# A change to a kernel

A Trainium2 kernel in raw Bass. Each change is traced through the code before it is run; then its result is given, and at the end why.

## The inputs

From the reference program:

~~~python
kernel_name = 'mk_gnn_resnorm_d4_gnn_r32_19a5b2'
~~~

The reference program's inputs, by name, type and shape:

~~~text
x: float32 [50000, 96]
src: int32 [25000]
dst: int32 [25000]
edge_attr_32: float32 [25000, 32]
L0_gnn_W1: float32 [96, 96]
L0_gnn_b1: float32 [96]
L0_gnn_W2: float32 [96, 96]
L0_gnn_b2: float32 [96]
L2_gnn_W1_msg: float32 [96, 96]
L2_gnn_W1_edge: float32 [32, 96]
L2_gnn_W1_root: float32 [96, 96]
L2_gnn_b1: float32 [96]
L2_gnn_W2_msg: float32 [96, 96]
L2_gnn_W2_edge: float32 [32, 96]
L2_gnn_W2_root: float32 [96, 96]
L2_gnn_b2: float32 [96]
L3_gnn_w2: float32 [2, 96, 96]
L3_gnn_b2: float32 [96]
L3_gnn_w3: float32 [3, 96, 96]
L3_gnn_b3: float32 [96]
L3_gnn_w4: float32 [4, 96, 96]
L3_gnn_b4: float32 [96]
L3_gnn_attn_w: float32 [288, 3]
L3_gnn_attn_b: float32 [3]
L3_gnn_fus_w: float32 [288, 96]
L3_gnn_fus_b: float32 [96]
L3_gnn_bn_gamma: float32 [96]
L3_gnn_bn_beta: float32 [96]
~~~

## The kernel

This version passes the check below. Parts that the changes do not touch are left out, as marked.

~~~python
import concourse.bass as bass
from concourse import mybir
from contextlib import ExitStack
F32 = mybir.dt.float32
F16 = mybir.dt.float16
BF16 = mybir.dt.bfloat16
I32 = mybir.dt.int32
U8 = mybir.dt.uint8
ALU = mybir.AluOpType
ACT = mybir.ActivationFunctionType
AX = mybir.AxisListType
N, E, C, DE = 50000, 25000, 96, 32
P = 128
Q = 4
GRP = P * Q
GROUPS = -(-E // GRP)
TILES = -(-N // GRP)
EP, NP = GROUPS * GRP, TILES * GRP
R = 7
# ... lines 20 to 25 stand in the diff
KEEP = 1.0 - ALPHA
EPS = 1e-5
BIG = 3.0e38
FAR = 1 << 17
IDX = GROUPS * Q
def build(nc, t):
    ctx = ExitStack()
    with ctx:
        sb = lambda n, s, d=F32: ctx.enter_context(nc.sbuf_tensor(n, s, d))
        pb = lambda n: ctx.enter_context(nc.psum_tensor(n, [P, 512], F32))
        sem = lambda n: ctx.enter_context(nc.semaphore(n))
        dram = lambda n, s: nc.dram_tensor(n, s, F32, kind="Internal").ap()
        aug = dram("aug", (NP, TW))
        hop_tab = dram("hop_tab", (NP + 2 * EP, C))
        x2_tab = dram("x2_tab", (NP, C))
        c1_tab = dram("c1_tab", (NP, C))
        x3_tab = dram("x3_tab", (NP, C))
        u3_tab = dram("u3_tab", (NP, C))
# ... lines 44 to 50 stand in the diff
        keep = sb("keep", [P, EP], U8)
        src_i = sb("src_i", [P, IDX], I32)
        dst_i = sb("dst_i", [P, IDX], I32)
        put_i = sb("put_i", [P, IDX], I32)
        hop_i = [sb("hopa_i", [P, IDX], I32), sb("hopb_i", [P, IDX], I32)]
        q_i = sb("q_i", [P, IDX], I32)
        sd_in = sb("sd_in", [P, IDX])
        w_hop = sb("w_hop", [P, IDX])
        w_out = sb("w_out", [P, IDX])
# ... lines 60 to 62 left out
        G = sb("G", [P, R, Q * TW])
        sc = sb("sc", [P, 3, GRP])
        eps_col = sb("eps_col", [P, 1])
        tmp = sb("tmp", [P, 2, QC])
# ... lines 67 to 70 left out
        def carve(at, cols, parts=P):
# ... lines 72 to 74 left out
        ps = ctx.enter_context(nc.psum_tensor("ps", [P, 8, 512], F32))
        bank = [ps[:, b, :] for b in range(8)]
        pin, pout, pmm = bank[0:3], bank[3:6], bank[6:8]
# ... lines 78 to 81 left out
        put = [sem(f"put{j}") for j in range(R)]
# ... lines 83 to 87 left out
        scanned = sem("scanned")
        tout = sem("tout")
        done = sem("done")
        freed = sem("freed")
        keeps = sem("keeps")
        pool_turn = sem("pool_turn")
        wr = [sem(f"wr{j}") for j in range(R)]
        ld = [sem(f"ld{j}") for j in range(R)]
        st = [sem(f"st{j}") for j in range(R)]
        def ge(eng, s, v):
            if isinstance(v, int) and v <= 0:
                return
            eng.wait_ge(s, v)
# ... lines 101 to 103 left out
            def step(self, ins):
                ins.then_inc(self.s, 1)
                self.n += 1
                self.eng.wait_ge(self.s, self.at + self.n)
# ... lines 108 to 112 left out
        def loop(eng, n, body, name=None, steps=0, first=True):
            at = chain_at[name] if name else 0
# ... lines 115 to 128 left out
        def barrier(eng, name):
            k = barriers["n"].get(name, 0) + 1
            barriers["n"][name] = k
            eng.drain().then_inc(bar, 1)
            eng.wait_ge(bar, 5 * k)
        S3, GAP3 = [0, 1, 0, 1, 0, 1, 2], [3, 3, 2, 2, 2, 2, 7]
        S2, GAP2 = [0, 1, 0, 1, 0, 1, 0], [1, 3, 2, 2, 2, 2, 2]
        def rows(tab, i, j, base=0, w=None):
            part = tab[bass.ds(i * (R * GRP) + (j * GRP + base), GRP), :]
            if w is not None:
                part = part[:, w[0]:w[1]]
            return part.rearrange("(p q) c -> p q c", p=P)
        def at(i, j, w, n=None, off=0):
            return bass.ds(i * (R * w) + (j * w + off), n or w)
        def v3(ap, w=C):
            return ap.rearrange("p (q c) -> p q c", c=w)
        def spread(ap):
            return ap.unsqueeze(2).to_broadcast([P, Q, C])
        SUM0, DSTS, HOP1, HOP2, HOPL, MAX1, MAX2, CHEB1, CHEB2, CHEB3 = 0, 1, 2, 3, 17, 18, 19, 20, 21, 22
        ROUNDS = (HOPL - HOP2) // 2
        def scans(k):
            return k if isinstance(k, int) and k <= DSTS else k - 1
        SCATTERS = (SUM0, HOPL, MAX1, MAX2, CHEB3)
# ... lines 152 to 156 left out
        def pipeline(eng, n, stages, name=None, steps=0, peel=True):
            top = max(lag for lag, _ in stages)
            base = chain_at[name] if name else 0
            per = steps
# ... lines 161 to 191 left out
        LD, LD_ALL = bases([("keep", 1, GI), ("gin", 2, TI), ("appnp", 2, TI), ("max1", 1, GI), ("conv1", 2, TI),
                            ("max2", 1, GI), ("conv2", 3, TI), ("cheb3", 1, GI), ("attend", 2, TI), ("norm", 2, TI)])
        ST, ST_ALL = bases([("gin", 2, TI), ("appnp", 1, TI), ("conv1", 1, TI), ("conv2", 2, TI), ("attend", 1, TI),
                            ("norm", 1, TI)])
        WR, WR_ALL = bases([("hops", 1, GI * HOPS), ("cheb1", 2, GI), ("cheb2", 2, GI)])
        PUT, PUT_ALL = bases([(k, Q, GI) for k in SCATTERS])
        def ring(start, cols, n=R, parts=P):
            return [carve(start + s * cols, cols, parts) for s in range(n)], start + n * cols
# ... lines 200 to 231 left out
        late0 = o
        d_x, o = ring(o, QC)
        d_z, o = ring(o, QC)
        d_w, o = ring(o, QC)
        d_t, o = ring(o, GRP, 3)
        d_y, o = ring(o, QC)
        d_s, o = ring(o, 4 * Q)
# ... lines 239 to 268 stand in the diff
            "gin": "summed turned copied mixed1 relued mixed2 used centred squared reduced rooted final",
# ... lines 270 to 283 stand in the diff
        block = ctx.enter_context(nc.Block())
        @block.sync
        def _(sp):
            sp.dma_start(src_i[:, :], t["src"].rearrange("(t p q) -> p t q", p=P, q=Q)).then_inc(setup_ld, 16)
            sp.dma_start(dst_i[:, :], t["dst"][1:EP + 1].rearrange("(t p q) -> p t q", p=P, q=Q)).then_inc(setup_ld, 16)
            sp.dma_start(put_i[:, :], t["dst"][2:EP + 2].rearrange("(t p q) -> p t q", p=P, q=Q)).then_inc(setup_ld, 16)
# ... lines 290 to 293 left out
            def load_dst(i, j, ch):
                ge(sp, keeps, cnt(i, j) - R + 1)
                sp.dma_start(keep_ld[j].bitcast(I32)[0:C, :], t["dst"][bass.ds(i * (R * GRP) + j * GRP, GRP + 1)].partition_broadcast(C)).then_inc(ld[j], 16)
# ... lines 297 to 304 left out
            def dense(ph, loads, stores, per=1):
                def load(i, j, ch):
                    ge(sp, dsem[ph, "used"], per * (cnt(i, j) - R + 1))
                    for dst, src, w in loads:
                        sp.dma_start(v3(dst[j], w), rows(src, i, j)).then_inc(ld[j], 16)
                def store(i, j, ch):
                    ge(sp, dsem[ph, "final"], cnt(i, j) + 1)
                    for src, dst, w in stores:
                        sp.dma_start(rows(dst, i, j), v3(src[j], w)).then_inc(st[j], 16)
                pipeline(sp, TI, [(0, load), (R, store)])
                for j in range(R):
                    sp.wait_ge(st[j], ST[ph] + 16 * len(stores) * TI)
                barrier(sp, "sp")
            dense("gin", [(gin_x, t["x"], C), (gin_z, agg_tab, C)], [(gin_o, hop_tab, C), (gin_a, aug, TW)])
            barrier(sp, "sp")
            def hop_store(k, h, parity):
# ... lines 321 to 329 left out
                sp.sem_inc(table_written, 1)
# ... lines 331 to 336 left out
            sp.dma_start(out_sc_[0], sc_keep_dram).then_inc(one["prep_ld"], 16)
            for n in range(2):
                sp.dma_start(w_mix[n][0:C, :], t[f"conv{n}_msg"]).then_inc(one["prep_ld"], 16)
                sp.dma_start(w_mix[n][C:P, :], t[f"conv{n}_edge"]).then_inc(one["prep_ld"], 16)
                sp.dma_start(w_root[n][0:C, :], t[f"conv{n}_root"]).then_inc(one["prep_ld"], 16)
                sp.dma_start(w_root[n][C:C + 1, :], t[f"conv{n}_b"].rearrange("(o c) -> o c", o=1)).then_inc(one["prep_ld"], 16)
            dense("appnp", [(d_x, hop_tab, C), (d_z, agg_tab, C)], [(d_o, x2_tab, C)])
            for n, (k, ph) in enumerate(((MAX1, "max1"), (MAX2, "max2"))):
# ... lines 345 to 351 stand in the diff
                    sp.wait_ge(one["cleared"], 2)
                pipeline(sp, GI, [(0, load_edges)])
                sp.wait_ge(one["zeroed"], 16 * (TILES + 2 + GROUPS))
                barrier(sp, "sp")
                if n == 0:
# ... lines 357 to 362 stand in the diff
                    sp.dma_start(rows(p_slot, i, j, w=(n * C, n * C + C)), v3(cheb_a[j])).then_inc(wr[j], 16)
                    sp.dma_start(rows(q_tab[n], i, j), v3(cheb_b[j])).then_inc(wr[j], 16)
                with sp.Fori(0, GI) as i:
                    for j in range(R):
                        store_cheb(i, j, None)
                for j in range(R):
# ... lines 369 to 386 stand in the diff
        def _(pl):
            ch = straight(pl, "pool")
            ch.step(nc.gpsimd.memset(ident[:, :], 0.0))
            ch.step(nc.gpsimd.affine_select(out=ident[:, :], in_=ident[:, :], compare_op=ALU.not_equal, fill=1.0,
# ... lines 391 to 397 left out
            pl.sem_inc(one["idents"], 1)
            end_straight(ch, "pool")
            def gather(k, table, w):
                def f(i, j, ch=None):
                    pl.wait_ge(staged, k * GROUPS + cnt(i, j) + 1)
                    pl.sem_inc(pool_turn, 1)
                    for q in range(Q):
                        pl.indirect_dma_start(G[:, j, q * w:q * w + w], None, table,
                                              bass.IndirectOffsetOnAxis(ap=get_st[:, j, q:q + 1], axis=0)).then_inc(got[j], 16)
                return f
            def scatter(k, table, w, src):
                def f(i, j, ch=None):
                    if isinstance(k, int) and k == SUM0:
                        pl.wait_ge(one["zeroed"], 16 * TILES)
# ... lines 412 to 418 stand in the diff
                    for q in range(Q):
                        pl.indirect_dma_start(table, bass.IndirectOffsetOnAxis(ap=put_st[:, j, q:q + 1], axis=0),
                                              src[j][:, q * w:q * w + w], None, bounds_check=NP - 1, oob_is_err=False).then_inc(put[j], 16)
                return f
            def scatter_pass(k, table, w, to, tw, src):
                pipeline(pl, GI, [(0, gather(k, table, w)), (R, scatter(k, to, tw, src))])
                for j in range(R):
                    pl.wait_ge(put[j], PUT[k] + 64 * GI)
                barrier(pl, "pool")
# ... lines 428 to 433 left out
            barrier(pl, "pool")
            barrier(pl, "pool")
            gather_pass(DSTS, aug, TW)
            barrier(pl, "pool")
            gather_pass(HOP1, aug, TW)
            barrier(pl, "pool")
# ... lines 440 to 442 left out
            scatter_pass(HOPL, hop_tab, C, agg_tab, C, out_rows)
            barrier(pl, "pool")
            scatter_pass(MAX1, x2_tab, C, agg_tab, C, out_rows)
# ... lines 446 to 463 stand in the diff
                        pe.wait_ge(before, g + 1)
                    ge(pe, got[j], 64 * (k * GI + i + 1))
# ... lines 466 to 484 stand in the diff
                pe.wait_ge(one["hot"], cnt(i, j) + 1)
                for q in range(Q):
                    row = onehot[q].bitcast(F16).rearrange("p (k n) -> p k n", k=2)
                    for k in range(2):
                        first = isinstance(i, int) and i == 0 and j == 0 and q == 0
                        last = nc.tensor.matmul(pmm[k][0:TILES, :], row[:, k, GRP:GRP + TILES], row[:, k, 0:GRP],
                                                start=first, stop=False, skip_group_check=True)
                last.then_inc(one["histed"], 1)
# ... lines 493 to 503 left out
            for n, d in enumerate((6, 7, 8)):
                for q in range(Q):
                    last = nc.tensor.transpose(bank[3 + n][:, q * TILES:(q + 1) * TILES], deg[d][0:TILES, q::Q], ident[0:TILES, 0:TILES])
            last.then_inc(one["step_pe"], 1)
            barrier(pe, "pe")
            def dturn(ph, src, ready, w=C, k=0):
                def f(i, j, ch):
                    if ready is None:
                        pe.wait_ge(ld[j], LD[ph] + 16 * nload[ph] * (i + 1))
                    else:
                        pe.wait_ge(dsem[ph, ready], cnt(i, j) + 1)
                    ge(pe, dsem[ph, "copied"], cnt(i, j) - GAP3[j] + 1)
                    for q in range(Q):
                        last = nc.tensor.transpose(pin[S3[j]][0:C, q * P:(q + 1) * P], src[j][:, q * C:q * C + C], ident[:, :])
                    last.then_inc(dsem[ph, "turned"], 1)
                return f
            def product(ph, lhs, weights, ready):
                def f(i, j, ch):
                    pe.wait_ge(dsem[ph, ready], cnt(i, j) + 1)
                    ge(pe, dsem[ph, "used"], cnt(i, j) - GAP2[j] + 1)
                    for q in range(Q):
                        last = nc.tensor.matmul(pmm[S2[j]][:, q * C:q * C + C], lhs[S3[j]][0:C + 1, q * P:(q + 1) * P], weights[0:C + 1, :],
                                                start=True, stop=True)
                    last.then_inc(dsem[ph, "mixed2"], 1)
# ... lines 528 to 537 left out
            def scan_pass(k, before=None):
                a, b = turn(k, before=before), turn_back(k)
                with pe.Fori(0, GI) as i:
                    for j in range(R):
                        a(i, j)
                        b(i, j)
# ... lines 544 to 551 left out
            pe.wait_ge(one["prep_ld"], 16 * 10)
            for n, (k, ph) in enumerate(((MAX1, "max1"), (MAX2, "max2"))):
                def mix(i, j, ch):
                    g = n * GROUPS + cnt(i, j)
                    pe.wait_ge(moved, GROUPS + g + 1)
                    pe.wait_ge(ld[j], LD[ph] + 16 * (i + 1))
                    ge(pe, scanned, scans(k) * GROUPS + cnt(i, j) - GAP2[j] + 1)
                    nc.tensor.matmul(pmm[S2[j]][0:C, :], w_mix[n], mix_r[S3[j]][:, :], start=True, stop=True).then_inc(mixed, 1)
                pipeline(pe, GI, [(0, turn(k, extra="max")), (0, mix), (0, turn_back(k))])
                barrier(pe, "pe")
# ... lines 562 to 570 stand in the diff
                    rows_out = C + 1 if kk == 0 else C
                    lhs = wh[0][0:C, (filt_at[n] + m) * (C + 1):(filt_at[n] + m) * (C + 1) + rows_out]
                    nc.tensor.matmul(bank[kk][0:rows_out, col:col + C], lhs, fus[0][0:C, n * C:(n + 1) * C],
                                     start=True, stop=True, skip_group_check=True)
            for kk in range(4):
                who = [n for n, (filt, _) in enumerate(FEATS) if kk in filt]
                rows_out = C + 1 if kk == 0 else C
                for x, n in enumerate(who):
                    s0 = (filt_at[n] + kk) * (C + 1)
                    last = nc.tensor.matmul(bank[4 + kk][0:rows_out, 0:3], wh[0][0:C, s0:s0 + rows_out], att[0][0:C, n * 3:n * 3 + 3],
# ... lines 581 to 613 stand in the diff
                last = nc.tensor.matmul(bank[0][:, n * C:(n + 1) * C], bn_wide[n][0:C, :], ident[0:C, 0:C], start=True, stop=True)
            last.then_inc(one["step_pe"], 1)
            barrier(pe, "pe")
            barrier(pe, "pe")
        @block.scalar
        def _(act):
            def stage(k, idx):
                def f(i, j, ch=None):
                    ge(act, taken, k * GROUPS + cnt(i, j) - R + 1)
                    nc.scalar.copy(get_st[:, j, :], idx[:, at(i, j, Q)]).then_inc(staged, 1)
                return f
            def finish(k, evacuate=True):
                def f(i, j, ch=None):
                    ge(act, put[j], PUT[k] + 64 * i)
                    nc.scalar.copy(put_st[:, j, :], put_i[:, at(i, j, Q)]).then_inc(put_ready, 1)
                    if evacuate:
                        act.wait_ge(tout, scans(k) * GROUPS + cnt(i, j) + 1)
                        nc.scalar.copy(out_r[:, j, :], pout[S3[j]][:, 0:QC]).then_inc(freed, 1)
                return f
# ... lines 633 to 649 left out
            def copied(ph, dst):
                def f(i, j, ch):
                    act.wait_ge(dsem[ph, "turned"], cnt(i, j) + 1)
                    ge(act, dsem[ph, "mixed1" if ph == "gin" else "mixed2"], cnt(i, j) - GAP3[j] + 1)
                    nc.scalar.copy(dst[S3[j]][0:C, :], pin[S3[j]][0:C, :]).then_inc(dsem[ph, "copied"], 1)
                return f
            def squares(ph, src, sq):
                def f(i, j, ch):
                    act.wait_ge(dsem[ph, "centred"], cnt(i, j) + 1)
                    ge(act, dsem[ph, "reduced"], cnt(i, j) - GAP3[j] + 1)
                    nc.scalar.activation(sq[S3[j]], src[j], ACT.Square).then_inc(dsem[ph, "squared"], 1)
                return f
            def roots(ph, s):
                def f(i, j, ch):
                    act.wait_ge(dsem[ph, "reduced"], cnt(i, j) + 1)
                    nc.scalar.activation(s[j][:, 3 * Q:4 * Q], s[j][:, 2 * Q:3 * Q], ACT.Sqrt, bias=eps_col[:, :], scale=1.0 / C).then_inc(dsem[ph, "rooted"], 1)
# ... lines 666 to 685 left out
            for n, k in enumerate((MAX1, MAX2)):
                pipeline(act, GI, [(0, stage(k, src_i)), (R, finish(k))])
                barrier(act, "act")
                ph = f"conv{n + 1}"
# ... lines 690 to 712 stand in the diff
            barrier(act, "act")
            pipeline(act, TI, [(0, squares("norm", d_y, d_sq)), (1, roots("norm", d_s))])
            barrier(act, "act")
        @block.vector
        def _(dve):
# ... lines 718 to 741 left out
            def keep_flags(i, j, ch):
                dve.wait_ge(ld[j], LD["keep"] + 16 * (i + 1))
                row = keep_ld[j].bitcast(I32)
                V.tensor_tensor(keep[0:C, at(i, j, GRP)], row[0:C, 1:GRP + 1], row[0:C, 0:GRP], ALU.is_equal).then_inc(keeps, 1)
            def onehots(i, j, ch):
                ge(dve, one["histed"], cnt(i, j))
                for q in range(Q):
                    row = onehot[q].bitcast(F16).rearrange("p (k n) -> p k n", k=2)
                    for n in range(2):
# ... lines 751 to 764 stand in the diff
                    if isinstance(k, int) and k == SUM0:
                        dve.wait_ge(keeps, cnt(i, j) + 1)
                    ge(dve, tout, g - GAP3[j] + 1)
                    ge(dve, scanned, g)
                    V.tensor_tensor_scan(sc[0:C, S3[j], :], m, src, sc[0:C, S3[j - 1], GRP - 1:GRP], *ops).then_inc(scanned, 1)
                return f
# ... lines 771 to 797 left out
            for n in range(3):
                last = V.tensor_copy(node_sc[:, n, :].rearrange("p (t q) -> p q t", q=Q),
# ... lines 800 to 808 left out
                def f(i, j, ch):
                    dve.wait_ge(dsem[ph, "squared"], cnt(i, j) + 1)
                    V.tensor_reduce(s[j][:, 2 * Q:3 * Q], v3(sq[S3[j]]), AX.X, ALU.add).then_inc(dsem[ph, "reduced"], 1)
                return f
            def scaled(ph, y, s, ch, i, j, out, nst):
# ... lines 814 to 849 left out
            def hop(k, h, old, last=False):
                sc_f = scan(k)
# ... lines 852 to 901 left out
                def f(i, j, ch):
                    scaled(ph, d_y, d_s, ch, i, j, d_o, nst).then_inc(dsem[ph, "final"], 1)
# ... lines 904 to 916 left out
            for n, k in enumerate((MAX1, MAX2)):
# ... lines 918 to 925 left out
                def conv_res(i, j, ch):
                    dve.wait_ge(dsem[ph, "mixed2"], cnt(i, j) + 1)
                    dve.wait_ge(ld[j], LD[ph] + 16 * nload[ph] * (i + 1))
                    if n:
# ... lines 930 to 932 left out
                        V.tensor_tensor(a, a, d_w[j], ALU.add).then_inc(dsem[ph, "used"], 1)
                        dve.wait_ge(dsem[ph, "used"], cnt(i, j) + 1)
                        centre(ph, d_y, d_s, ch, j, None)
                    else:
                        V.tensor_tensor(d_y[j], pmm[S2[j]][:, 0:QC], d_z[j], ALU.add).then_inc(dsem[ph, "used"], 1)
                        dve.wait_ge(dsem[ph, "used"], cnt(i, j) + 1)
                        ge(dve, st[j], ST[ph] + 16 * i)
                        V.scalar_tensor_tensor(d_o[j], d_y[j], 0.01, d_y[j], ALU.mult, ALU.max).then_inc(dsem[ph, "final"], 1)
                def conv_out(i, j, ch):
                    ch.step(scaled(ph, d_y, d_s, ch, i, j, d_o, 2))
                    V.tensor_tensor(v3(d_u[j]), v3(d_o[j]), spread(out_sc_[0][:, at(i, j, Q)]), ALU.mult).then_inc(dsem[ph, "final"], 1)
                if n:
                    pipeline(dve, TI, [(1, conv_res), (2, reduce(ph, d_sq, d_s)), (3, conv_out)], "dve", steps=R * 6)
# ... lines 946 to 982 stand in the diff
            V.tensor_scalar(H(0, 1), W(0, 1), -1.0, None, ALU.mult)
            V.tensor_tensor(H(1, 0), W(1, 0), W(1, 2), ALU.subtract)
            V.tensor_scalar(H(1, 1), W(1, 1), -1.0, None, ALU.mult)
# ... lines 986 to 990 left out
            for n in range(3):
                c = filt_at[n] * (C + 1) + C
                last = V.tensor_copy(wh[0][0:C, c:c + 1], wb[0][0:C, n:n + 1])
            ch.step(last)
            dve.sem_inc(one["step_dve"], 1)
            dve.wait_ge(one["step_pe"], 3)
            for kk in range(4):
                kr = C + 1 if kk == 0 else C
                V.tensor_copy(w_feat[kk][0:kr, LOGIT:LOGIT + 3], bank[4 + kk][0:kr, 0:3])
# ... lines 1000 to 1036 stand in the diff
            ch.step(V.bn_stats(stats[0][0:C, (TILES - 1) * 6:TILES * 6], pmm[S2[R - 1]][0:C, :].rearrange("c (q p) -> c q p", q=Q)[:, :, 0:real]))
            end_straight(ch, "dve")
            barrier(dve, "dve")
            ch = straight(dve, "dve")
            b_ = bn[0][0:C, :]
            ch.step(V.bn_aggr(b_[:, 0:2], stats[0][0:C, :]))
            dve.sem_inc(one["step_dve"], 1)
# ... lines 1044 to 1067 left out
def kernel(**inp):
# ... lines 1069 to 1080 left out
    arrays = {
        "x": padded(a["x"], NP, 0),
        "src": padded(a["src"], EP, N),
        "dst": padded(a["dst"], EP + 1, N, front=(-1,)),
        "edge_t": np.ascontiguousarray(padded(a["edge_attr_32"], EP, 0).T),
        "gin_w1": a["L0_gnn_W1"], "gin_b1": a["L0_gnn_b1"], "gin_w2": a["L0_gnn_W2"], "gin_b2": a["L0_gnn_b2"],
# ... lines 1087 to 1095 stand in the diff
        for part, name in (("msg", "_msg"), ("edge", "_edge"), ("root", "_root")):
            arrays[f"conv{n}_{part}"] = a[f"L2_gnn_W{n + 1}{name}"]
        arrays[f"conv{n}_b"] = a[f"L2_gnn_b{n + 1}"]
    arrays = {k: np.ascontiguousarray(v) for k, v in arrays.items()}
# ... lines 1100 to 1108 left out
~~~

## The check

Each version is built for the chip and then run in the instruction-level simulator with its race detector on. The run must end, and the outputs must be finite and agree with the reference within bounds. A version can fail by a data race, a semaphore race, a deadlock, NaN or inf, wrong values, a read of memory that it has not written, or a refusal by the build. The simulator fills memory that was never written with NaN and refuses most reads of bytes that still belong to an earlier tile.

## Change 1, to the kernel above

~~~diff
--- before.py
+++ after.py
@@ -20,6 +20,7 @@
 GI, TI = GROUPS // R, TILES // R
 assert GI * R == GROUPS and TI * R == TILES
 QC = Q * C
+FW = 3 * C + 3
 TW = 100
 HOPS = 16
 ALPHA = 0.1
@@ -44,7 +45,7 @@
         agg_tab = dram("agg_tab", (NP, C))
         q_tab = [dram("q1_tab", (EP + GRP, C)), dram("q2_tab", (EP + GRP, C))]
         p_slot = dram("p_slot", (EP, 2 * C))
-        p_tab = dram("p_tab", (NP, 3 * C))
+        f_tab = dram("f_tab", (NP, FW))
         h_tab = dram("h_tab", (NP, C))
         sc_keep_dram = dram("out_sc_keep", (P, TILES * Q))
         ident = sb("ident", [P, P])
@@ -239,30 +240,33 @@
         d_sq, o = ring(o, QC, 3)
         d_o, o = ring(o, QC)
         d_u, o = ring(o, QC)
-        zeros2, _ = ring(late0, 2 * Q * 3 * C, 1)
+        zeros2, _ = ring(late0, 2 * Q * FW, 1)
         o = late0
-        w_feat, o = ring(o, 291, 4)
+        w_feat, o = ring(o, FW, 4)
+        bn, o = ring(o, 16, 1)
+        late1 = o
         cheb_a, o = ring(o, QC)
         cheb_b, o = ring(o, QC)
-        cheb_p, o = ring(o, 3 * QC)
-        o = late0 + 4 * 291
+        cheb_p, o = ring(o, 3 * QC, 3)
+        cheb_t, o = ring(o, GRP, 6)
+        cheb_f, o = ring(o, Q * FW)
+        o = late1
         a_x, o = ring(o, QC)
-        a_p, o = ring(o, 3 * QC)
-        a_t, o = ring(o, GRP, 12)
+        a_f, o = ring(o, Q * FW)
+        a_t, o = ring(o, GRP, 3)
         a_h, o = ring(o, QC)
         a_s, o = ring(o, 8 * Q)
         stats, o = ring(o, TILES * 6, 1)
-        fus_b, o = ring(o, C, 1)
-        bn, o = ring(o, 16, 1)
-        bn_wide, o = ring(o, P, 2)
+        assert o < late1 + 20000
+        bn_wide, o = ring(late1 + 20000, P, 2)
         bn_row, o = ring(o, 2 * C, 1)
-        o = late0 + 4 * 291
+        o = late1
         wt, o = ring(o, 9 * C, 1)
         wh, o = ring(o, 9 * (C + 1), 1)
         wb, o = ring(o, 3, 1)
         att, o = ring(o, 9, 1)
         fus, o = ring(o, 3 * C, 1)
-        att_b, o = ring(o, 3, 1)
+        att_b, o = ring(o, FW, 1)
         FEATS = [((0, 1), 195), ((0, 1, 2), 99), ((0, 1, 2, 3), 0)]
         LOGIT, WIDE, filt_at = C, [291, 291, 195, 99], [0, 2, 5]
         dsem = {(ph, n): sem(f"{ph}_{n}") for ph, ns in {
@@ -270,14 +274,21 @@
             "appnp": "used centred squared reduced rooted final",
             "conv1": "turned copied mixed2 used final",
             "conv2": "turned copied mixed2 used centred squared reduced rooted final",
-            "attend": "turned copied mixed2 topped raised used turned2 final",
+            "attend": "turned copied mixed2 topped raised summed scaled shared used turned2 final",
             "norm": "used centred squared reduced rooted final"}.items() for n in ns.split()}
         one = {n: sem(n) for n in "idents hot histed cleared puts zeroed step_pe step_dve step_act prep_ld ones_set".split()}
         table_written = sem("table_written")
+        fturned = sem("fturned")
+        fcopied = sem("fcopied")
+        fmixed = sem("fmixed")
+        thirds = sem("thirds")
+        fread = sem("fread")
         outdone = sem("outdone")
         put_ready = sem("put_ready")
         KU = {SUM0: 0, HOPL: 1, MAX1: 2, MAX2: 3, CHEB3: 4}
-        OUTD = {HOPL: 0, CHEB3: GROUPS}
+        OUTD = (HOPL, CHEB3)
+        FBANK, FGAP = [4, 5, 4], [1, 3, 2]
+        FCREDIT = 4 * 2
         nload = {"gin": 2, "conv1": 2, "conv2": 3}
         def cnt(i, j):
             return i * R + j
@@ -345,7 +356,7 @@
                 def load_edges(i, j, ch):
                     ge(sp, mixed, n * GROUPS + cnt(i, j) - GAP3[j] + 1)
                     if n == 0:
-                        part = p_tab[bass.ds(i * (2 * R * GRP) + 2 * j * GRP, 2 * GRP), :].rearrange("(p q) c -> p (q c)", p=P)
+                        part = f_tab[bass.ds(i * (2 * R * GRP) + 2 * j * GRP, 2 * GRP), :].rearrange("(p q) c -> p (q c)", p=P)
                         sp.dma_start(part, zeros2[0]).then_inc(one["zeroed"], 16)
                     sp.dma_start(mix_r[S3[j]][C:P, :], t["edge_t"][:, bass.ds(i * (R * GRP) + j * GRP, GRP)]).then_inc(ld[j], 16)
                 if n == 0:
@@ -357,6 +368,13 @@
                     dense("conv1", [(d_x, x2_tab, C), (d_z, agg_tab, C)], [(d_o, c1_tab, C)])
                 else:
                     dense("conv2", [(d_x, c1_tab, C), (d_z, agg_tab, C), (d_w, x2_tab, C)], [(d_o, x3_tab, C), (d_u, u3_tab, C)])
+            for dst, src in ((wt[0][0:C, :], t["cheb_w"]), (wb[0][0:C, :], t["cheb_b"]), (att[0][0:C, :], t["att_w"]),
+                             (att_b[0][C:C + 1, :], t["att_b"].rearrange("(o c) -> o c", o=1)),
+                             (fus[0][0:C, :], t["fus_w"]),
+                             (bn[0][0:C, 4:5], t["bn_g"].rearrange("(c o) -> c o", o=1)),
+                             (bn[0][0:C, 5:6], t["bn_b"].rearrange("(c o) -> c o", o=1))):
+                sp.dma_start(dst, src).then_inc(one["prep_ld"], 16)
+            barrier(sp, "sp")
             for n, ph in enumerate(("cheb1", "cheb2")):
                 def store_cheb(i, j, ch):
                     sp.wait_ge(done, (HOPS - 1 + n) * GROUPS + cnt(i, j) + 1)
@@ -369,18 +387,11 @@
                     sp.wait_ge(wr[j], WR[ph] + 32 * GI)
                 barrier(sp, "sp")
             def load_p(i, j, ch):
-                sp.wait_ge(put[j], PUT[CHEB3] + 64 * i) if not (isinstance(i, int) and i == 0) else None
-                sp.dma_start(v3(cheb_p[j], 3 * C)[:, :, 0:2 * C], rows(p_slot, i, j)).then_inc(ld[j], 16)
+                ge(sp, fturned, 3 * (cnt(i, j) - GAP3[j] + 1))
+                sp.dma_start(v3(cheb_p[S3[j]], 3 * C)[:, :, 0:2 * C], rows(p_slot, i, j)).then_inc(ld[j], 16)
             pipeline(sp, GI, [(0, load_p)])
             barrier(sp, "sp")
-            for dst, src in ((wt[0][0:C, :], t["cheb_w"]), (wb[0][0:C, :], t["cheb_b"]), (att[0][0:C, :], t["att_w"]),
-                             (att_b[0][C:C + 1, :], t["att_b"].rearrange("(o c) -> o c", o=1)),
-                             (fus[0][0:C, :], t["fus_w"]), (fus_b[0][:, :], t["fus_b"].partition_broadcast(P)),
-                             (bn[0][0:C, 4:5], t["bn_g"].rearrange("(c o) -> c o", o=1)),
-                             (bn[0][0:C, 5:6], t["bn_b"].rearrange("(c o) -> c o", o=1))):
-                sp.dma_start(dst, src).then_inc(one["prep_ld"], 16)
-            barrier(sp, "sp")
-            dense("attend", [(a_x, x3_tab, C), (a_p, p_tab, 3 * C)], [(a_h, h_tab, C)], per=4)
+            dense("attend", [(a_x, x3_tab, C), (a_f, f_tab, FW)], [(a_h, h_tab, C)])
             barrier(sp, "sp")
             dense("norm", [(d_x, x3_tab, C), (d_z, h_tab, C)], [(d_o, t["out"], C)])
         @block.gpsimd
@@ -412,7 +423,7 @@
                     pl.wait_ge(put_ready, KU[k] * GROUPS + cnt(i, j) + 1)
                     pl.sem_inc(pool_turn, 1)
                     if k in OUTD:
-                        pl.wait_ge(outdone, OUTD[k] + cnt(i, j) + 1)
+                        pl.wait_ge(*((outdone, cnt(i, j) + 1) if k == HOPL else (fread, 4 * cnt(i, j) + 4)))
                     else:
                         pl.wait_ge(freed, scans(k) * GROUPS + cnt(i, j) + 1)
                     pl.sem_inc(pool_turn, 1)
@@ -446,18 +457,19 @@
             barrier(pl, "pool")
             scatter_pass(MAX2, c1_tab, C, agg_tab, C, out_rows)
             barrier(pl, "pool")
+            barrier(pl, "pool")
             gather_pass(CHEB1, u3_tab, C)
             barrier(pl, "pool")
             gather_pass(CHEB2, q_tab[0], C)
             barrier(pl, "pool")
-            scatter_pass(CHEB3, q_tab[1], C, p_tab, 3 * C, cheb_p)
-            barrier(pl, "pool")
+            scatter_pass(CHEB3, q_tab[1], C, f_tab, FW, cheb_f)
             barrier(pl, "pool")
             barrier(pl, "pool")
             barrier(pl, "pool")
         @block.tensor
         def _(pe):
-            def turn(k, extra=None, before=None):
+            def turn(k, extra=None, before=None, ring_=(pin, S3, GAP3)):
+                banks, S, GAP = ring_
                 def f(i, j, ch=None):
                     g = cnt(i, j)
                     if before is not None:
@@ -466,19 +478,20 @@
                     if extra == "max":
                         ge(pe, moved, (k - MAX1 + 1) * GROUPS + g - GAP3[j] + 1)
                     else:
-                        ge(pe, scanned, scans(k) * GROUPS + g - GAP3[j] + 1)
+                        ge(pe, scanned, scans(k) * GROUPS + g - GAP[j] + 1)
                     w = TW if before is not None else C
                     for q in range(Q):
-                        last = nc.tensor.transpose(pin[S3[j]][0:C, q::Q], G[:, j, q * w:q * w + C], ident[:, :])
+                        last = nc.tensor.transpose(banks[S[j]][0:C, q::Q], G[:, j, q * w:q * w + C], ident[:, :])
                     last.then_inc(taken, 1)
                 return f
-            def turn_back(k):
+            def turn_back(k, ring_=(pout, S3, GAP3)):
+                banks, S, GAP = ring_
                 def f(i, j, ch=None):
                     g = scans(k) * GROUPS + cnt(i, j)
                     pe.wait_ge(scanned, g + 1)
-                    ge(pe, freed, g - GAP3[j] + 1)
+                    ge(pe, freed, g - GAP[j] + 1)
                     for q in range(Q):
-                        last = nc.tensor.transpose(pout[S3[j]][:, q * C:q * C + C], sc[0:C, S3[j], q::Q], ident[0:C, 0:C])
+                        last = nc.tensor.transpose(banks[S[j]][:, q * C:q * C + C], sc[0:C, S3[j], q::Q], ident[0:C, 0:C])
                     last.then_inc(tout, 1)
                 return f
             def hist(i, j, ch):
@@ -562,9 +575,6 @@
                 ph = f"conv{n + 1}"
                 pipeline(pe, TI, [(0, dturn(ph, d_x, None)), (1, product(ph, d_t, w_root[n], "copied"))])
                 barrier(pe, "pe")
-            for k in (CHEB1, CHEB2, CHEB3):
-                scan_pass(k)
-                barrier(pe, "pe")
             pe.wait_ge(one["step_dve"], 4)
             for n, (filt, col) in enumerate(FEATS):
                 for m, kk in enumerate(filt):
@@ -581,33 +591,55 @@
                                             start=(x == 0), stop=(x == len(who) - 1))
             last.then_inc(one["step_pe"], 1)
             barrier(pe, "pe")
-            def a_turn(kk):
-                def f(i, j, ch):
-                    if kk == 0:
-                        pe.wait_ge(ld[j], LD["attend"] + 32 * (i + 1))
-                    ge(pe, dsem["attend", "copied"], 4 * cnt(i, j) + kk - 1)
+            for k in (CHEB1, CHEB2):
+                scan_pass(k)
+                barrier(pe, "pe")
+            def f_turn(i, j, ch):
+                for n in range(3):
+                    x = 3 * cnt(i, j) + n
+                    if n == 2:
+                        pe.wait_ge(thirds, cnt(i, j) + 1)
+                    elif n == 0:
+                        pe.wait_ge(ld[j], LD["cheb3"] + 16 * (i + 1))
+                    ge(pe, fcopied, x - FGAP[n] + 1)
                     for q in range(Q):
-                        s_ = a_x[j][:, q * C:q * C + C] if kk == 0 else a_p[j][:, q * 3 * C + (kk - 1) * C:q * 3 * C + kk * C]
-                        last = nc.tensor.transpose(bank[kk % 2][0:C, q * P:(q + 1) * P], s_, ident[:, :])
-                    last.then_inc(dsem["attend", "turned"], 1)
-                return f
+                        at_ = q * 3 * C + n * C
+                        last = nc.tensor.transpose(bank[FBANK[n]][0:C, q * P:(q + 1) * P],
+                                                   cheb_p[S3[j]][:, at_:at_ + C], ident[:, :])
+                    last.then_inc(fturned, 1)
+            def f_mix(i, j, ch):
+                pe.wait_ge(fcopied, 3 * cnt(i, j) + 3)
+                for q in range(Q):
+                    ge(pe, fread, 4 * cnt(i, j) + q - 1)
+                    for n in range(3):
+                        last = nc.tensor.matmul(bank[6 + q % 2][:, 0:WIDE[n + 1]], cheb_t[S2[j] * 3 + n][0:C, q * P:(q + 1) * P],
+                                                w_feat[n + 1][0:C, 0:WIDE[n + 1]], start=(n == 0), stop=(n == 2), skip_group_check=True)
+                    last.then_inc(fmixed, 1)
+            pe.sem_inc(fmixed, FCREDIT)
+            pipeline(pe, GI, [(0, turn(CHEB3, ring_=(bank[0:2], S2, GAP2))), (0, turn_back(CHEB3, ring_=(bank[2:4], S2, GAP2))),
+                              (1, f_turn), (1, f_mix)])
+            barrier(pe, "pe")
+            def a_turn(i, j, ch):
+                pe.wait_ge(ld[j], LD["attend"] + 32 * (i + 1))
+                ge(pe, dsem["attend", "copied"], cnt(i, j) - GAP2[j] + 1)
+                for q in range(Q):
+                    last = nc.tensor.transpose(bank[S2[j]][0:C, q * P:(q + 1) * P], a_x[j][:, q * C:q * C + C], ident[:, :])
+                last.then_inc(dsem["attend", "turned"], 1)
             def a_mix(i, j, ch):
                 pe.wait_ge(one["ones_set"], 3)
-                pe.wait_ge(dsem["attend", "copied"], 4 * cnt(i, j) + 4)
+                pe.wait_ge(dsem["attend", "copied"], cnt(i, j) + 1)
+                ge(pe, dsem["attend", "summed"], cnt(i, j))
                 for q in range(Q):
-                    ge(pe, dsem["attend", "used"], 4 * cnt(i, j) + q - 3)
-                    for kk in range(4):
-                        kr = C + 1 if kk == 0 else C
-                        last = nc.tensor.matmul(bank[2 + q][:, 0:WIDE[kk]], a_t[S3[j] * 4 + kk][0:kr, q * P:(q + 1) * P], w_feat[kk][0:kr, 0:WIDE[kk]],
-                                                start=(kk == 0), stop=(kk == 3), skip_group_check=True)
-                    last.then_inc(dsem["attend", "mixed2"], 1)
+                    last = nc.tensor.matmul(bank[2 + q][:, 0:FW], a_t[S3[j]][0:C + 1, q * P:(q + 1) * P], w_feat[0][0:C + 1, :],
+                                            start=True, stop=True)
+                last.then_inc(dsem["attend", "mixed2"], 1)
             def a_back(i, j, ch):
-                pe.wait_ge(dsem["attend", "used"], 4 * cnt(i, j) + 4)
+                pe.wait_ge(dsem["attend", "used"], cnt(i, j) + 1)
                 ge(pe, dsem["attend", "final"], cnt(i, j) - GAP2[j] + 1)
                 for q in range(Q):
                     last = nc.tensor.transpose(pmm[S2[j]][0:C, q * P:(q + 1) * P], a_h[j][:, q * C:q * C + C], ident[:, :])
                 last.then_inc(dsem["attend", "turned2"], 1)
-            pipeline(pe, TI, [(0, a_turn(0)), (0, a_turn(1)), (0, a_turn(2)), (0, a_turn(3)), (0, a_mix), (1, a_back)])
+            pipeline(pe, TI, [(0, a_turn), (1, a_mix), (3, a_back)])
             barrier(pe, "pe")
             pe.wait_ge(one["step_dve"], 6)
             for n in range(2):
@@ -690,23 +722,33 @@
                 tail = [(2, squares(ph, d_y, d_sq)), (3, roots(ph, d_s))] if n else []
                 pipeline(act, TI, [(0, copied(ph, d_t))] + tail)
                 barrier(act, "act")
+            barrier(act, "act")
             stage_pass(CHEB1, src_i)
             barrier(act, "act")
             stage_pass(CHEB2, q_i)
             barrier(act, "act")
-            pipeline(act, GI, [(0, stage(CHEB3, q_i)), (R, finish(CHEB3, evacuate=False))])
-            barrier(act, "act")
-            barrier(act, "act")
-            def a_copied(kk):
-                def f(i, j, ch):
-                    act.wait_ge(dsem["attend", "turned"], 4 * cnt(i, j) + kk + 1)
-                    ge(act, dsem["attend", "mixed2"], 4 * (cnt(i, j) - GAP3[j] + 1))
-                    nc.scalar.copy(a_t[S3[j] * 4 + kk][0:C, :], bank[kk % 2][0:C, :]).then_inc(dsem["attend", "copied"], 1)
-                return f
+            def f_copied(i, j, ch):
+                for n in range(3):
+                    act.wait_ge(fturned, 3 * cnt(i, j) + n + 1)
+                    act.wait_ge(fmixed, FCREDIT + 4 * (cnt(i, j) - GAP2[j] + 1))
+                    nc.scalar.copy(cheb_t[S2[j] * 3 + n][0:C, :], bank[FBANK[n]][0:C, :]).then_inc(fcopied, 1)
+            pipeline(act, GI, [(0, stage(CHEB3, q_i)), (R, finish(CHEB3, evacuate=False)), (R - 1, f_copied)])
+            barrier(act, "act")
+            def a_copied(i, j, ch):
+                act.wait_ge(dsem["attend", "turned"], cnt(i, j) + 1)
+                ge(act, dsem["attend", "mixed2"], cnt(i, j) - GAP3[j] + 1)
+                nc.scalar.copy(a_t[S3[j]][0:C, :], bank[S2[j]][0:C, :]).then_inc(dsem["attend", "copied"], 1)
+            def a_scaled(i, j, ch):
+                act.wait_ge(dsem["attend", "scaled"], cnt(i, j) + 1)
+                ge(act, st[j], ST["attend"] + 16 * i)
+                for q in range(Q):
+                    e = a_s[j][:, Q + 3 * q + 2:Q + 3 * q + 3]
+                    ins = nc.scalar.activation(a_h[j][:, q * C:q * C + C], a_f[j][:, q * FW:q * FW + C], ACT.Copy, scale=e)
+                ins.then_inc(dsem["attend", "shared"], 1)
             def a_exp(i, j, ch):
                 act.wait_ge(dsem["attend", "topped"], cnt(i, j) + 1)
                 nc.scalar.activation(a_s[j][:, Q:4 * Q], a_s[j][:, Q:4 * Q], ACT.Exp).then_inc(dsem["attend", "raised"], 1)
-            pipeline(act, TI, [(0, a_copied(kk)) for kk in range(4)] + [(1, a_exp)])
+            pipeline(act, TI, [(0, a_copied), (1, a_exp), (2, a_scaled)])
             barrier(act, "act")
             act.wait_ge(one["step_dve"], 5)
             nc.scalar.activation(bn[0][0:C, 2:3], bn[0][0:C, 1:2], ACT.Sqrt, bias=eps_col[0:C, :]).then_inc(one["step_act"], 1)
@@ -751,14 +793,12 @@
                         V.tensor_scalar(row[:, n, 0:GRP], iota_lo[0].bitcast(F16), lo_hi[:, 2 * n, at(i, j, Q, 1, q)], None, ALU.is_equal)
                         last = V.tensor_scalar(row[:, n, GRP:GRP + P], iota_hi[0].bitcast(F16), lo_hi[:, 2 * n + 1, at(i, j, Q, 1, q)], None, ALU.is_equal)
                 last.then_inc(one["hot"], 1)
-            def scan(k, data=None, mask=None, op=None):
-                data = data or [b[0:C, :] for b in pin]
-                slot = S3
+            def scan(k, mask=None, banks=pin, S=S3):
                 def f(i, j, ch=None):
                     g = scans(k) * GROUPS + cnt(i, j)
                     if mask is None:
                         dve.wait_ge(taken, k * GROUPS + cnt(i, j) + 1)
-                        src, m, ops = pin[S3[j]][0:C, :], keep[0:C, at(i, j, GRP)], (ALU.mult, ALU.add)
+                        src, m, ops = banks[S[j]][0:C, :], keep[0:C, at(i, j, GRP)], (ALU.mult, ALU.add)
                     else:
                         dve.wait_ge(mixed, (k - MAX1) * GROUPS + cnt(i, j) + 1)
                         src, m, ops = pmm[S2[j]][0:C, :], mask[0:C, at(i, j, GRP)], (ALU.add, ALU.max)
@@ -946,37 +986,8 @@
                 else:
                     pipeline(dve, TI, [(1, conv_res)])
                 barrier(dve, "dve")
-            for n, k in enumerate((CHEB1, CHEB2)):
-                sc_f = scan(k)
-                def cheb(i, j, ch):
-                    g = scans(k) * GROUPS + cnt(i, j)
-                    sc_f(i, j)
-                    dve.wait_ge(tout, g + 1)
-                    ge(dve, wr[j], WR["cheb1" if n == 0 else "cheb2"] + 32 * i)
-                    w = spread(w_out[:, at(i, j, Q)])
-                    V.tensor_tensor(v3(cheb_a[j]), v3(pout[S3[j]][:, 0:QC]), w, ALU.mult).then_inc(freed, 1)
-                    dve.wait_ge(freed, g + 1)
-                    V.tensor_tensor(v3(cheb_b[j]), v3(cheb_a[j]), w, ALU.mult).then_inc(done, 1)
-                with dve.Fori(0, GI) as i:
-                    for j in range(R):
-                        cheb(i, j, None)
-                barrier(dve, "dve")
-            sc_l = scan(CHEB3)
-            def cheb_last(i, j, ch):
-                g = scans(CHEB3) * GROUPS + cnt(i, j)
-                sc_l(i, j)
-                dve.wait_ge(tout, g + 1)
-                a, b = tmp[:, j % 2, :], v3(cheb_p[j], 3 * C)
-                V.tensor_tensor(v3(a), v3(pout[S3[j]][:, 0:QC]), spread(w_out[:, at(i, j, Q)]), ALU.mult).then_inc(freed, 1)
-                dve.wait_ge(freed, g + 1)
-                dve.wait_ge(ld[j], LD["cheb3"] + 16 * (i + 1))
-                V.scalar_tensor_tensor(b[:, :, 2 * C:3 * C], v3(a), -2.0, b[:, :, 0:C], ALU.mult, ALU.add).then_inc(outdone, 1)
-            with dve.Fori(0, GI) as i:
-                for j in range(R):
-                    cheb_last(i, j, None)
-            barrier(dve, "dve")
             ch = straight(dve, "dve")
-            dve.wait_ge(one["prep_ld"], 16 * 18)
+            dve.wait_ge(one["prep_ld"], 16 * 17)
             W = lambda n, m: wt[0][0:C, (filt_at[n] + m) * C:(filt_at[n] + m + 1) * C]
             H = lambda n, m: wh[0][0:C, (filt_at[n] + m) * (C + 1):(filt_at[n] + m) * (C + 1) + C]
             V.tensor_copy(H(0, 0), W(0, 0))
@@ -1000,37 +1011,73 @@
                 V.tensor_copy(w_feat[kk][0:kr, 0:C], bank[kk][0:kr, 0:C])
                 if WIDE[kk] > C + 3:
                     ch.step(V.tensor_copy(w_feat[kk][0:kr, C + 3:WIDE[kk]], bank[kk][0:kr, C + 3:WIDE[kk]]))
-            ch.step(V.tensor_tensor(w_feat[0][C:C + 1, LOGIT:LOGIT + 3], w_feat[0][C:C + 1, LOGIT:LOGIT + 3], att_b[0][C:C + 1, :], ALU.add))
+            ch.step(V.tensor_tensor(w_feat[0][C:C + 1, :], w_feat[0][C:C + 1, :], att_b[0][C:C + 1, :], ALU.add))
             end_straight(ch, "dve")
             barrier(dve, "dve")
+            for n, k in enumerate((CHEB1, CHEB2)):
+                sc_f = scan(k)
+                def cheb(i, j, ch):
+                    g = scans(k) * GROUPS + cnt(i, j)
+                    sc_f(i, j)
+                    dve.wait_ge(tout, g + 1)
+                    ge(dve, wr[j], WR["cheb1" if n == 0 else "cheb2"] + 32 * i)
+                    w = spread(w_out[:, at(i, j, Q)])
+                    V.tensor_tensor(v3(cheb_a[j]), v3(pout[S3[j]][:, 0:QC]), w, ALU.mult).then_inc(freed, 1)
+                    dve.wait_ge(freed, g + 1)
+                    V.tensor_tensor(v3(cheb_b[j]), v3(cheb_a[j]), w, ALU.mult).then_inc(done, 1)
+                with dve.Fori(0, GI) as i:
+                    for j in range(R):
+                        cheb(i, j, None)
+                barrier(dve, "dve")
+            def cheb_last(i, j, ch):
+                g = scans(CHEB3) * GROUPS + cnt(i, j)
+                dve.wait_ge(tout, g + 1)
+                a, b = tmp[:, j % 2, :], v3(cheb_p[S3[j]], 3 * C)
+                V.tensor_tensor(v3(a), v3(bank[2 + S2[j]][:, 0:QC]), spread(w_out[:, at(i, j, Q)]), ALU.mult).then_inc(freed, 1)
+                dve.wait_ge(freed, g + 1)
+                dve.wait_ge(ld[j], LD["cheb3"] + 16 * (i + 1))
+                V.scalar_tensor_tensor(b[:, :, 2 * C:3 * C], v3(a), -2.0, b[:, :, 0:C], ALU.mult, ALU.add).then_inc(thirds, 1)
+            def f_rows(i, j, ch):
+                dve.wait_ge(put_ready, KU[CHEB3] * GROUPS + cnt(i, j) + 1)
+                for q in range(Q):
+                    dve.wait_ge(fmixed, FCREDIT + 4 * cnt(i, j) + q + 1)
+                    V.tensor_copy(cheb_f[j][:, q * FW:(q + 1) * FW], bank[6 + q % 2][:, 0:FW]).then_inc(fread, 1)
+            pipeline(dve, GI, [(0, scan(CHEB3, banks=bank[0:2], S=S2)), (0, cheb_last), (1, f_rows)])
+            barrier(dve, "dve")
             for s_ in range(3):
-                V.memset(a_t[s_ * 4][C:C + 1, :], 1.0).then_inc(one["ones_set"], 1)
+                V.memset(a_t[s_][C:C + 1, :], 1.0).then_inc(one["ones_set"], 1)
             wide = ps[:, 2:2 + Q, :]
-            def a_soft(i, j, ch):
-                dve.wait_ge(dsem["attend", "mixed2"], 4 * cnt(i, j) + 4)
-                s_ = a_s[j]
-                logit = wide[:, :, LOGIT:LOGIT + 3]
+            def a_sum(i, j, ch):
+                dve.wait_ge(dsem["attend", "mixed2"], cnt(i, j) + 1)
+                s_, f_ = a_s[j], v3(a_f[j], FW)
+                logit = f_[:, :, LOGIT:LOGIT + 3]
                 e3 = s_[:, Q:4 * Q].rearrange("p (q k) -> p q k", k=3)
+                V.tensor_tensor(f_, wide[:, :, 0:FW], f_, ALU.add).then_inc(dsem["attend", "summed"], 1)
+                dve.wait_ge(dsem["attend", "summed"], cnt(i, j) + 1)
                 ch.step(V.tensor_reduce(s_[:, 0:Q], logit, AX.X, ALU.max))
                 V.tensor_tensor(e3, logit, s_[:, 0:Q].unsqueeze(2).to_broadcast([P, Q, 3]), ALU.subtract).then_inc(dsem["attend", "topped"], 1)
+            def a_soft(i, j, ch):
+                s_ = a_s[j]
+                e3 = s_[:, Q:4 * Q].rearrange("p (q k) -> p q k", k=3)
                 dve.wait_ge(dsem["attend", "raised"], cnt(i, j) + 1)
                 ch.step(V.tensor_reduce(s_[:, 4 * Q:5 * Q], e3, AX.X, ALU.add))
                 ch.step(V.reciprocal(s_[:, 4 * Q:5 * Q], s_[:, 4 * Q:5 * Q]))
-                ch.step(V.tensor_tensor(e3, e3, s_[:, 4 * Q:5 * Q].unsqueeze(2).to_broadcast([P, Q, 3]), ALU.mult))
-                ge(dve, st[j], ST["attend"] + 16 * i)
-                for n in (2, 1, 0):
+                V.tensor_tensor(e3, e3, s_[:, 4 * Q:5 * Q].unsqueeze(2).to_broadcast([P, Q, 3]), ALU.mult).then_inc(dsem["attend", "scaled"], 1)
+            def a_fuse(i, j, ch):
+                dve.wait_ge(dsem["attend", "shared"], cnt(i, j) + 1)
+                f_ = v3(a_f[j], FW)
+                for n in (1, 0):
                     col = FEATS[n][1]
                     for q in range(Q):
-                        h = a_h[j][:, q * C:q * C + C]
-                        ins = V.scalar_tensor_tensor(h, wide[:, q, col:col + C], e3[:, q, n:n + 1], fus_b[0][:, :] if n == 2 else h, ALU.mult, ALU.add)
-                        if n == 0:
-                            ins.then_inc(dsem["attend", "used"], 1)
-                        elif q == Q - 1:
-                            ch.step(ins)
+                        h, e = a_h[j][:, q * C:q * C + C], a_s[j][:, Q + 3 * q + n:Q + 3 * q + n + 1]
+                        ins = V.scalar_tensor_tensor(h, f_[:, q, col:col + C], e, h, ALU.mult, ALU.add)
+                    if n:
+                        ch.step(ins)
+                ins.then_inc(dsem["attend", "used"], 1)
             def a_stats(i, j, ch):
                 dve.wait_ge(dsem["attend", "turned2"], cnt(i, j) + 1)
                 V.bn_stats(stats[0][0:C, at(i, j, 6)], pmm[S2[j]][0:C, :]).then_inc(dsem["attend", "final"], 1)
-            pipeline(dve, TI, [(0, a_soft), (1, a_stats)], "dve", steps=R * 6)
+            pipeline(dve, TI, [(1, a_sum), (2, a_soft), (3, a_fuse), (4, a_stats)], "dve", steps=R * 4)
             ch = straight(dve, "dve")
             real = (N - (TILES - 1) * GRP) // Q
             dve.wait_ge(dsem["attend", "final"], TILES)
@@ -1087,9 +1134,9 @@
         "cheb_w": np.concatenate([w.T for n in (2, 3, 4) for w in a[f"L3_gnn_w{n}"]], axis=1),
         "cheb_b": np.stack([a[f"L3_gnn_b{n}"] for n in (2, 3, 4)], axis=1),
         "att_w": a["L3_gnn_attn_w"].reshape(3, C, 3).transpose(1, 0, 2).reshape(C, 9),
-        "att_b": a["L3_gnn_attn_b"],
+        "att_b": np.concatenate([a["L3_gnn_fus_b"], a["L3_gnn_attn_b"], a["L3_gnn_fus_b"], a["L3_gnn_fus_b"]]),
         "fus_w": a["L3_gnn_fus_w"].reshape(3, C, C).transpose(1, 0, 2).reshape(C, 3 * C),
-        "fus_b": a["L3_gnn_fus_b"], "bn_g": a["L3_gnn_bn_gamma"], "bn_b": a["L3_gnn_bn_beta"],
+        "bn_g": a["L3_gnn_bn_gamma"], "bn_b": a["L3_gnn_bn_beta"],
     }
     arrays["dst"][-1] = N + 1
     for n in range(2):
~~~

### Trace

1. The hunks, in order.
- Constants: `FW = 3*C+3` = 291.
- DRAM: `p_tab` (NP, 288) becomes `f_tab` (NP, 291).
- Late SBUF rings: `w_feat` 4x291 and `bn` at `late0`; `late1` = late0+1180; `cheb_p` 7 to 3 slots; new `cheb_t` (6) and `cheb_f` (7); `a_p` becomes `a_f`; `a_t` 12 to 3; `att_b` 291 wide; `fus_b` gone; `bn_wide` at late1+20000.
- Semaphores: attend `summed scaled shared`; `fturned fcopied fmixed thirds fread`; `OUTD` becomes a tuple.
- sync: zeroing of `f_tab`; weight loads and their barrier moved before cheb1; `load_p` gated on `fturned`; attend loads `a_f`.
- gpsimd: CHEB3 gated on `fread`, 291-wide rows scattered from `cheb_f`; one barrier moved.
- tensor: bank rings as arguments; `f_turn`, `f_mix`; `a_turn`, `a_mix`, `a_back` rewritten; the scans follow the weight preparation.
- scalar: `f_copied`, one `a_copied`, `a_scaled`.
- vector: `scan` arguments; cheb passes after the weights; `cheb_last`, `f_rows`; attend in four stages.
- host: `att_b` has 291 values.

2. Algebra. Previously P rows were scattered and multiplied per node; now they are multiplied per edge row and the product is scattered. The product is row-wise and zero rows give zero, so the two agree. `w_feat[n + 1]` meets column block n of P, as `a_p` block kk-1 met `w_feat[kk]`. Widths 291, 291, 195, 99 put filters in columns 0, 99, 195, with logits at 96. Start comes on n=0, width 291, so the narrower products add inside it. The bias `fus_b` sits in all three blocks; softmax weights sum to one, so it returns once. `att_b` order is 96+3+96+96, matching the columns. Values agree.

3. Zeroing. `zeros2` holds 8 rows x 291 = 2328 elements, and 49 DMAs x 1024 rows = 50176 = NP. It starts at `d_x` (2688 elements), so it does not reach `d_z`. `zeroed` still counts `TILES + 2 + GROUPS`.

4. Late layout, in elements from late1. Chebyshev: 2688+2688+3456+3072+8148 = 20052. Attend: 2688+8148+1536+2688+224+588 = 15872, below the asserted 20000. Top: late0+1180+20000+256+192 = late0+21628; the old top was late0+22136. Space shrinks. Does `bn`, now inside `d_x`, get lost? It is loaded after conv2's barrier; later rings start at late1; the norm loads overwrite it only after the second barrier past attend. Tensor's `step_dve` 6 wait for the bn products precedes its arrival there. The vector's tail is left out, but the printed order puts batch-norm preparation before that barrier. `bn_wide` starts past the d rings, which end at late0+18928.

5. Moved weights. Loads total 10+7 = 17, and the wait is `16 * 17`. Barriers between conv2 and cheb1: sync, gpsimd, tensor, scalar and vector each gain one, and each loses the one after cheb3. gpsimd keeps three after `scatter_pass`; sync has attend, plain and norm, also three. The bias add reads all 291 columns of row C: copies 0:C, LOGIT and 99:291 of kk=0 precede it, and the last of them is stepped. VectorE is a strict FIFO, and that step's semaphore is waited on, so the exposed read-after-write hazard is closed.

6. CHEB3 bank rings. `turn` uses banks 0-1, `turn_back` 2-3, `f_turn` 4-5, `f_mix` 6-7. GAP2 for slots 0,1,0,1,0,1,0: j=0 follows j=6 (1), j=1 follows j=5 (3), others 2. FBANK 4,5,4: n=0 follows the former n=2 (1), n=1 has 3, n=2 has 2. Each write waits for the matching reader: `scanned`, `freed`, `fcopied`, `fread`. For `f_mix`, g=1, q=0 waits fread >= 3, so bank 6's last read (index 2) is done. The Trainium skill's collision rule, two engines in one bank and quadrant, is respected.

7. Credit. `pe.sem_inc(fmixed, FCREDIT)` gives 8. `f_copied` waits 8+4(g-GAP2+1): g=0 8, g=1 4, g=2 12. At g=2, slot 0's former user g=0 has finished four products, 8+4 = 12. At g=7 the value is 8+28 = 36, all of g=6. At g=48 (j=6, gap 2) it is 8+188 = 196, all through g=46. `f_rows` adds q+1. The credit precedes every matmul on the same queue, so no other increment can stand in for it.

8. Buffers in CHEB3. `load_p` waits fturned >= 3(g-GAP3+1), all three transposes of the slot's former user. `cheb_last` waits `ld` before reading and writing; `f_turn` n=2 waits `thirds`. `f_rows` waits `put_ready`, raised after `put[j]` reached PUT+64i, so the old scatter has left `cheb_f[j]`; the new one waits fread 4g+4. All closed.

9. Is there a cycle? Scalar trip t runs stage(t), finish(t-7), f_copied(t-6), taking list order, since the pipeline body is left out. Tensor trip g+1 runs turn(g+1), turn_back(g+1), f_turn(g), f_mix(g). f_mix(g) q=2 needs f_rows(g) q=0, hence finish(g) at scalar trip g+7. Before it, stage(g+7) needs turn(g), done; f_copied(g) at trip g+6 needs f_turn(g), done; finish(g) needs scatter(g-7). That scatter needs f_rows(g-7) and finish(g-7), trip g. Vector trip g+1 runs scan(g+1), cheb_last(g+1), f_rows(g); the first two need turn(g+1) and turn_back(g+1), both before f_mix(g). load_p(g+1) needs at most f_turn(g-1). gather(g+1) follows scatter(g-7). Every dependence points backward. The last trip drains likewise: finish(48) follows f_copied(48).

10. Attend dependences. Tensor trip t: a_turn(t), a_mix(t-1), a_back(t-3). Vector: a_sum(t-1), a_soft(t-2), a_fuse(t-3), a_stats(t-4). Scalar: a_copied(t), a_exp(t-1), a_scaled(t-2). a_back(t-3) needs a_fuse(t-3), behind a_sum(t-1), whose product precedes a_back. a_fuse(t-3) needs a_scaled(t-3), scalar trip t-1, which needs a_soft(t-3), vector trip t-1. a_stats(t-4) needs a_back of trip t-1. No cycle.

11. Attend hazards. `a_mix` waits `summed` >= g before reusing banks 2-5, whose only reader is now `a_sum`. `a_sum` has no `ld` wait; `a_turn` waits 32(i+1), covering both loads, and `turned`, `copied`, `mixed2` carry that order. `a_scaled` waits `st` before writing `a_h`; the store itself waits `final`, after tensor's read. `used` now counts one per tile and follows the last `a_f` read, matching `per=1`. Steps per tile: 1+2+1 = 4, and `steps=R * 4`. `a_t` row C is covered by `ones_set`.

12. New operands. `a_sum` takes one PSUM and one SBUF input, which VectorE allows. `ACT.Copy` with a `[P, 1]` scale: the Trainium skill lists a per-partition pointer scale for ACTIVATE and says Copy gets its own operand handling, without forbidding this. Every product fits one bank (1164 of 2048 bytes).

13. Weighing. No fault was met. The riskiest access is `f_rows` overwriting `cheb_f[j]` under an older scatter, closed by `dve.wait_ge(put_ready, KU[CHEB3] * GROUPS + cnt(i, j) + 1)`. Residual doubt lies in the hidden pipeline order at lag R-1 and in Copy's scale operand. The forecast is a pass.

Verdict before the run: it passes the check (chance of passing: 80 in 100).

### Result

The version passed the check.

## Why change 1 passed

A near version deadlocked:

~~~text
DeadlockException: Deadlock detected!
simulate(): machine quiescent with 29 timeline(s) still parked — deadlock:
  Core 0: PE waits for DVE, DVE waits for PE.
  The program has branches, so an instruction said to be still to come may never run.
  Core 0: PE is stuck at I-8295 (Matmult, kernel.py:614): fread (Sem216) is 0 and must be >= 1. DVE I-16798 (TensorCopy, kernel.py:1042) would add 1, but comes 6 instructions after I-16789, where DVE is stuck; 55 more instructions would add to it.
[cut]
~~~

From that version to this one (the hunks that bear on the fault; 5 others are left out):

~~~diff
--- before.py
+++ after.py
@@ -1039,7 +1041,7 @@
                 dve.wait_ge(put_ready, KU[CHEB3] * GROUPS + cnt(i, j) + 1)
                 for q in range(Q):
-                    dve.wait_ge(fmixed, 4 * cnt(i, j) + q + 1)
+                    dve.wait_ge(fmixed, FCREDIT + 4 * cnt(i, j) + q + 1)
                     V.tensor_copy(cheb_f[j][:, q * FW:(q + 1) * FW], bank[6 + q % 2][:, 0:FW]).then_inc(fread, 1)
-            pipeline(dve, GI, [(0, scan(CHEB3, banks=bank[0:2], S=S2)), (0, cheb_last), (2, f_rows)])
+            pipeline(dve, GI, [(0, scan(CHEB3, banks=bank[0:2], S=S2)), (0, cheb_last), (1, f_rows)])
             barrier(dve, "dve")
             for s_ in range(3):
~~~

Most easily broken was the cycle between tensor and vector in CHEB3. `f_mix(g)` runs in tensor trip g+1. Its third product waits `ge(pe, fread, 4 * cnt(i, j) + q - 1)`, which is 4g+1 at q=2, so the first copy of `f_rows(g)` must already have run. `(1, f_rows)` places that copy in vector trip g+1, behind `scan` and `cheb_last` of g+1. These need `turn` and `turn_back` of g+1, which the tensor queue issues before `f_mix(g)`.

The near version had `(2, f_rows)`. `f_rows(0)` then stood behind `scan` and `cheb_last` of group 2, whose transposes stand behind `f_mix(0)`. That fits the message: a Matmult needs `fread` >= 1 (4*0+2-1) and reads 0, and the TensorCopy that would add 1 lies 6 instructions beyond the stuck DVE I-16789. The message does not name what I-16789 waits for; likely it is `taken` for group 2, on which `scan` of group 2 waits before `cheb_last` can wait on `tout`, since "DVE waits for PE" and the first product's `fmixed` increment is already issued ahead of the stuck one.

The deciding rule is in the code: two in-order queues must not each place what the other needs behind their own wait. The message confirms that such a cycle stops the run.

The trace in hindsight. Step 9 decided it: "both before f_mix(g)" is the order that lag 2 destroyed. One false number: step 4 says "the old top was late0+22136". The old rings sum to 1164+2688+8064+6144+2688+224+588+96+16+256+192 = 22120; space still shrinks, to late0+21628. Steps 9 and 10 assumed the list order inside a trip, because the `pipeline` body is left out; the near run's vector block fits that order, since a deeper stage issued first would have let `f_rows(0)` precede group 2. The pass settles step 13's two doubts for the check: the lag R-1 order, and `ACT.Copy` with a per-partition scale. Neither was run on a chip.

To carry over. When a stage with a small PSUM ring is added to software pipelines on several engines, unroll one trip of each queue and check that the reader freeing a bank is not issued behind a stage that needs work the blocked writer's queue has yet to issue.
